# A change to a kernel

A Trainium2 kernel in raw Bass. Each change is traced through the code before it is run; then its result is given, and at the end why.

## The inputs

The reference program's inputs, by name, type and shape:

~~~text
L0_attn_x: float32 [16, 512, 128]
L0_attn_Wq: float32 [128, 128]
L0_attn_Wk: float32 [128, 128]
L0_attn_Wv: float32 [128, 128]
L0_attn_Wproj: float32 [128, 128]
L0_attn_lambda_q1: float32 [4]
L0_attn_lambda_k1: float32 [4]
L0_attn_lambda_q2: float32 [4]
L0_attn_lambda_k2: float32 [4]
L0_ffn_ln1_w: float32 [128]
L0_ffn_ln2_w: float32 [128]
L0_ffn_Wq: float32 [128, 128]
L0_ffn_Wk: float32 [128, 32]
L0_ffn_Wv: float32 [128, 32]
L0_ffn_Wo: float32 [128, 128]
L0_ffn_Wr: float32 [128, 8]
L0_ffn_Wg: float32 [8, 128, 256]
L0_ffn_Wu: float32 [8, 128, 256]
L0_ffn_Wd: float32 [8, 256, 128]
L1_attn_Wq: float32 [8, 128, 128]
L1_attn_bq: float32 [8, 128]
L1_attn_Wk: float32 [8, 128, 128]
L1_attn_bk: float32 [8, 128]
L1_attn_Wv: float32 [8, 128, 128]
L1_attn_bv: float32 [8, 128]
L1_attn_Wo: float32 [8, 128, 128]
L1_attn_bo: float32 [8, 128]
L1_attn_ln1_s: float32 [8, 128]
L1_attn_ln1_b: float32 [8, 128]
L1_attn_W1: float32 [8, 128, 512]
L1_attn_b1: float32 [8, 512]
L1_attn_W2: float32 [8, 512, 128]
L1_attn_b2: float32 [8, 128]
L1_attn_ln2_s: float32 [8, 128]
L1_attn_ln2_b: float32 [8, 128]
L1_ffn_fast_b: float32 [16, 16]
L1_ffn_w_fc: float32 [512, 128]
L1_ffn_w_proj: float32 [128, 512]
L1_ffn_u: float32 [512, 16]
L1_ffn_v: float32 [16, 128]
L1_ffn_gate: float32 []
~~~

## The kernel

This version passes the check below. Parts that the changes do not touch are left out, as marked.

~~~python
from contextlib import ExitStack
import concourse.bass as bass
from concourse import mybir
F32 = mybir.dt.float32
BF16 = mybir.dt.bfloat16
F32R = mybir.dt.float32r
ALU = mybir.AluOpType
ACT = mybir.ActivationFunctionType
AX = mybir.AxisListType
P = 128
SEQ = 512
NT = SEQ // P
# ... lines 13 to 20 left out
HEAD_COLS = 1280
# ... lines 22 to 32 left out
def tile_of(T, b, t):
    return T[:, ds(NT * b + t, 1), :].rearrange("p a d -> p (a d)")
def grouped_attention(nc, C, XT, H, G, T, R, NB):
    VD = 8
    KV = 4
    KR = 6 * HD
    RING = 5
    BUF = 3
    LATER = {0: (512, 384), 2: (896, 128), 1: (1024, 256)}
    KEPT = ((0, 4, 8, 12), (16, 13, 10, 7))
    FIRST = ((0,), (2,))
    SECOND = ((1,), (3,))
    AHEAD = 11
    ROWS_AT = (0, 3, 1, 2)
    LAST_MAX = 24 * NB - 1
    own = []
    with ExitStack() as ctx:
        def sb(name, shape, dt=F32):
            return ctx.enter_context(nc.sbuf_tensor("ga_" + name, shape, dt))
        def sem(name):
            own.append(nc.alloc_semaphore(name="ga_" + name))
            return own[-1]
        wout = sb("wout", [P, P])
        wq, wk, wv, rope, k_rope, pair_sum = (
# ... lines 57 to 71 left out
        qT = [G["q0"]] + [q12[:, k, :, :] for k in range(BUF - 1)]
        kT = [G["k0"]] + [k12[:, k, :, :] for k in range(BUF - 1)]
        V = [G["v0"]] + [v12[:, k, :, :, :] for k in range(BUF - 1)]
        PT = sb("PT", [P, RING, 20, P])
# ... lines 76 to 125 left out
        m_stored = sem("m_stored")
        q_loaded = sem("q_loaded")
        k_loaded = sem("k_loaded")
        m_loaded = sem("m_loaded")
        max_filled = sem("max_filled")
        max_taken = sem("max_taken")
        shift_ready = sem("shift_ready")
        m_turned = sem("m_turned")
        mT_copied = sem("mT_copied")
        scored = sem("scored")
        probs = sem("probs")
        av_ready = sem("av_ready")
        o_copied = sem("o_copied")
        o_turned = sem("o_turned")
        o_used = sem("o_used")
        y_ready = sem("y_ready")
        yT_filled = sem("yT_filled")
        yT_copied = sem("yT_copied")
        proj_filled = sem("proj_filled")
        sum_done = sem("sum_done")
        clipped = sem("clipped")
        squared = sem("squared")
# ... lines 148 to 162 left out
        def exists(c):
            return 0 <= c < NB
# ... lines 165 to 170 left out
        def pe_program(pe):
# ... lines 172 to 175 left out
            def turn_x(c):
                bank_free()
                pe.wait_ge(xn_ready, c)
                for t in range(NT):
                    last = pe.transpose(M[:, t * P:(t + 1) * P], xn[:, t, :], C["ident"][:, :])
                last.then_inc(xT_filled, 1)
                taken[0] = (xT_copied, c)
# ... lines 183 to 202 left out
            def project_v(c):
                bank_free()
                for t in range(NT):
                    last = pe.matmul(M[:, t * 32:(t + 1) * 32], xnT[:, t * P:(t + 1) * P], wv[:, :],
                                     start=(t == 0), stop=(t == NT - 1), skip_group_check=True)
                last.then_inc(v_filled, 1)
                taken[0] = (v_taken, c)
            def turn_max(c):
                bank_free()
                pe.wait_ge(shift_ready, c + 1)
                for t in range(NT):
                    last = pe.transpose(Mb[0:48, t * P:(t + 1) * P],
                                        mp[:, ROWS_AT[t], :, :, :].rearrange("p i j h -> p (i j h)"),
                                        C["identb"][:, :])
                last.then_inc(m_turned, 1)
                taken[0] = (mT_copied, c + 1)
# ... lines 219 to 226 left out
            def turn_y(p):
                bank_free()
                pe.wait_ge(y_ready, p + 1)
                for t in range(NT):
                    last = pe.transpose(M[:, t * P:(t + 1) * P], y[:, t, :],
                                        C["ident"][:, :])
                last.then_inc(yT_filled, 1)
                taken[0] = (yT_copied, p + 1)
            def project_out(p):
# ... lines 236 to 238 left out
                for t in range(NT):
                    last = pe.matmul(M[:, t * P:(t + 1) * P], yT[:, t * P:(t + 1) * P], wout[:, :],
                                     start=(t == 0), stop=(t == NT - 1), skip_group_check=True)
# ... lines 242 to 251 left out
            def route(r):
                bank_free()
                for t in range(NT):
                    last = pe.matmul(M[:, t * E:(t + 1) * E], hT[:, t * P:(t + 1) * P], wr[:, :],
                                     start=(t == 0), stop=(t == NT - 1), skip_group_check=True)
                last.then_inc(logits_filled, 1)
                taken[0] = (logits_taken, r + 1)
            def rank(r):
                bank_free()
                pe.wait_ge(sel_ready, r + 1)
                pe.matmul(M[:, 0:NT * E], matsb[:, 0, :], sel[:, :, :], start=True, stop=False,
                          skip_group_check=True)
                for t in range(1, NT):
                    pe.matmul(M[:, t * E:NT * E], matsb[:, 1, :], sel[:, 0:NT - t, :], start=False,
                              stop=False, skip_group_check=True)
                for t in range(NT):
                    last = pe.matmul(M[:, NT * E:NT * E + E], matsb[:, 1, :], sel[:, t, :],
                                     start=False, stop=(t == NT - 1), skip_group_check=True)
                last.then_inc(ranks_filled, 1)
                taken[0] = (ranks_taken, r + 1)
            def operands(n, i, height):
                pair, buf = n % 8, (n // 8) % BUF
                r = slice(64 * i, 64 * i + height)
                return qT[buf][r, pair, :], kT[buf][r, pair // 2, :]
            def mask(banks, turned):
                for half in range(2):
                    for i in range(2):
                        r = slice(64 * i, 64 * i + 64)
                        pe.matmul(banks[:, i, :].rearrange("p (a n) -> p a n", a=NT)[
                                      :, :, 64 * half:64 * half + 64],
                                  C["half_masks"][r, turned, half, :],
                                  C["identb"][r, r].unsqueeze(1).to_broadcast([64, NT, 64]),
                                  start=(half == 0), stop=False, skip_group_check=True)
            def score(n, part):
                u = 3 * n + part
                if n % 8 == 0 and part == 0:
                    pe.wait_ge(m_loaded, 32 * (n // 8 + 1))
                if n == 8 and part == 0:
                    pe.wait_ge(ones_loaded, 32)
                max_before = u + 3 * AHEAD - 2
                if max_before <= LAST_MAX:
                    pe.wait_ge(max_taken, max_before + 1)
                else:
                    pe.wait_ge(probs, u - 2)
                banks = score_banks(u)
                if part == 0:
                    mask(banks, 1)
                for j in ((0, 1, 2, 3), (0, 2), (1,))[part]:
                    for i in range(2):
                        q, k = operands(n, i, KR + 3)
                        bank = banks[:, i, :]
                        if part == 0:
                            o, cols, q0 = (3 - j if i else j) * P, P, j * P
                        else:
                            o, cols = LATER[j]
                            o, q0 = o - 512 * part, SEQ - cols
                        last = pe.matmul(bank[:, o:o + cols], k[:, j * P:(j + 1) * P],
                                         q[:, q0:q0 + cols], start=(part > 0),
                                         stop=(part > 0 or j == 3), skip_group_check=True)
                last.then_inc(scored, 1)
            def max_scores(n, part):
                u = 3 * n + part
                if n >= 8 and n % 8 == 0 and part == 0:
                    pe.wait_ge(q_loaded, 32 * (n // 8))
                    pe.wait_ge(k_loaded, 32 * (n // 8))
                score_before = u - 3 * AHEAD - 1
                if score_before >= 0:
                    pe.wait_ge(probs, score_before + 1)
                elif u >= 3:
                    pe.wait_ge(max_taken, u - 2)
                banks = max_banks(u)
                if part == 0:
                    mask(banks, 0)
                for a, o in ((0, 0), (2, P), (3, 2 * P), (1, 3 * P)) if part == 0 else (
                        (3, 0), (1, 3 * P)) if part == 1 else ((2, 0),):
                    for i in range(2):
                        q, k = operands(n, i, KR)
                        k0, cols = (a * P, P) if part == 0 else (0, a * P)
                        last = pe.matmul(banks[:, i, o:o + cols], q[:, a * P:(a + 1) * P],
                                         k[:, k0:k0 + cols], start=(part > 0),
                                         stop=(part > 0 or a == 1), skip_group_check=True)
                last.then_inc(max_filled, 1)
            def weigh(n, tiles):
                for j in tiles:
                    for c in range(4):
                        at = KEPT[c % 2][j]
                        last = pe.matmul(O[32 * c:32 * c + 32, j * P:SEQ],
                                         V[(n // 4) % BUF][:, j, n % 4, :],
                                         PT[:, (2 * n + c // 2) % RING, at:at + NT - j, :].rearrange(
                                             "p a q -> p (a q)"),
                                         start=(j == 0), stop=(j == 3), skip_group_check=True)
                return last
            def scan(m):
                for part in range(3):
                    max_scores(m, part)
            scan(0)
            scan(1)
            turn_x(1)
            scan(2)
            project_q(1)
            scan(3)
            project_qs(1)
            project_kk(1)
            for b in range(-1, NB + 1):
                p, c, c2, c3, r = b - 1, b + 1, b + 2, b + 3, b - 2
                for s in range(8):
                    n = 8 * b + s + 1
                    m = 8 * b + s + 1 + AHEAD
                    group = 4 * b + s // 2 - 1
                    attending, scanning = 0 <= n < 8 * NB, 0 <= m < 8 * NB and b > -2
                    weighing = 0 <= group < 4 * NB
                    if attending:
                        score(n, 0)
                    if scanning:
                        max_scores(m, 0)
                    if attending:
                        score(n, 1)
                    if s == 0 and exists(p):
                        turn_o(p, 2)
                    if s == 1 and exists(r):
                        turn_h(r)
                    if s == 2 and exists(p):
                        turn_o(p, 3)
                    if s == 3 and exists(r):
                        rank(r)
                    if s == 4 and exists(b):
                        turn_o(b, 0)
                    if s == 5 and exists(c):
                        turn_max(c)
                    if s == 6 and exists(b):
                        turn_o(b, 1)
                    if s == 7 and exists(c3):
                        project_qs(c3)
                    if weighing and s % 2 == 0:
                        pe.wait_ge(probs, 6 * group + 6)
                        if group:
                            pe.wait_ge(o_copied, group)
                        weigh(group, FIRST[0])
                    if weighing and s % 2 == 1:
                        weigh(group, SECOND[0])
                    if scanning:
                        max_scores(m, 1)
                    if attending:
                        score(n, 2)
                    if scanning:
                        max_scores(m, 2)
                    if s == 0 and exists(c2):
                        sum_k(c2)
                    if s == 1 and exists(r):
                        route(r)
                    if s == 2 and exists(c2):
                        project_v(c2)
                    if s == 3 and exists(p):
                        turn_y(p)
                    if s == 4 and exists(p):
                        project_out(p)
                    if s == 5 and exists(c3):
                        turn_x(c3)
                    if s == 6 and exists(c3):
                        project_q(c3)
                    if s == 7 and exists(c3):
                        project_kk(c3)
                    if weighing and s % 2 == 0:
                        weigh(group, FIRST[1])
                    if weighing and s % 2 == 1:
                        weigh(group, SECOND[1]).then_inc(av_ready, 1)
        def act_program(act):
            def copy_xT(c):
                act.wait_ge(xT_filled, c)
                if c > 1:
                    act.wait_ge(v_filled, c - 1)
                act.activation(xnT[:, :], M[:, :], ACT.Copy).then_inc(xT_copied, 1)
# ... lines 424 to 437 left out
            def copy_max(c):
                act.wait_ge(m_turned, c + 1)
                if c:
                    act.wait_ge(m_stored, 16 * c)
                act.activation(mT[:, :], Mb[0:48, 0:SEQ], ACT.Copy).then_inc(mT_copied, 1)
# ... lines 443 to 448 left out
            def copy_yT(p):
                act.wait_ge(yT_filled, p + 1)
                act.activation(yT[:, :], M[:, :], ACT.Copy).then_inc(yT_copied, 1)
# ... lines 452 to 464 left out
            def exponentials(n, part):
                u = 3 * n + part
                act.wait_ge(scored, u + 1)
                if part == 0 and n >= RING:
                    act.wait_ge(av_ready, (n - RING) // 2 + 1)
                pt, s = PT[:, n % RING, :, :], score_banks(u)
                def blocks(i, first, n):
                    return s[:, i, first * P:(first + n) * P].rearrange("p (a q) -> p a q", q=P)
                if part == 0:
                    act.activation(pt[:, 0:16, :].rearrange("p (a b) q -> p a b q", b=4)[:, :, 0, :],
                                   blocks(0, 0, 4), ACT.Exp, scale=SCALE)
                    last = act.activation(
                        pt[:, 7:19, :].rearrange("p (a b) q -> p a b q", b=3)[:, :, 0, :],
                        blocks(1, 0, 4), ACT.Exp, scale=SCALE)
                elif part == 1:
                    for i, at in ((0, 1), (1, 17)):
                        act.activation(pt[:, at:at + 3, :], blocks(i, 0, 3), ACT.Exp, scale=SCALE)
                    last = act.activation(pt[:, 9:12:2, :], s[:, :, 3 * P:4 * P], ACT.Exp, scale=SCALE)
                else:
                    last = act.activation(
                        pt[:, 2:20, :].rearrange("p (i a) q -> p i (a q)", i=2)[:, :, 3 * P:5 * P],
                        s[:, :, 0:2 * P], ACT.Exp, scale=SCALE)
                last.then_inc(probs, 1)
# ... lines 488 to 493 left out
            copy_xT(1)
            for b in range(-1, NB + 1):
                p, c, c2, c3, r = b - 1, b + 1, b + 2, b + 3, b - 2
                for s in range(8):
# ... lines 498 to 500 left out
                        copy_o(p, 2)
                    if s == 2 and exists(p):
                        copy_o(p, 3)
                    if s == 4 and exists(b):
                        copy_o(b, 0)
                    if s == 6 and exists(b):
                        copy_o(b, 1)
                    if attending:
                        exponentials(n, 0)
                    if s == 1 and exists(r):
                        copy_h(r)
                    if s == 5 and exists(c):
                        copy_max(c)
                    if attending:
                        exponentials(n, 1)
                        exponentials(n, 2)
                    if s == 0 and exists(c2):
                        copy_sum(c2)
                    if s == 2 and exists(c2):
                        copy_v(c2)
                    if s == 3 and exists(r):
                        ratios(r)
                    if s == 3 and exists(p):
                        copy_yT(p)
                    if s == 5 and exists(c3):
                        copy_xT(c3)
                    if s == 6 and 0 <= p < NB - 1:
                        squares(p)
        def pool_program(pool):
            def scales(c):
                pool.wait_ge(stats_ready, c)
                pool.tensor_tensor(rstd[:, 0, :], mv[:, c % 2, :, 1], C["ln_eps"][:, :], ALU.add)
                pool.drain()
                pool.tensor_tensor(rstd[:, 0, :], rstd[:, 0, :], C["half"][:, 0:NT], ALU.pow)
                pool.drain()
                pool.tensor_tensor(rstd[:, 1, :], mv[:, c % 2, :, 1], rstd[:, 0, :], ALU.mult)
                pool.drain()
                pool.tensor_tensor(rstd[:, 1, :], rstd[:, 1, :], rstd[:, 0, :], ALU.mult)
# ... lines 539 to 541 left out
                pool.tensor_tensor(rstd[:, 1, :], rstd[:, 1, :], C["half"][:, 0:NT], ALU.pow)
# ... lines 543 to 553 left out
                for t in range(NT):
                    last = pool.tensor_scalar(tile_of(H, c, t), tile_of(XT, c, t), mv[:, c % 2, t, 0:1],
                                              rstd[:, 0, t:t + 1], ALU.subtract, ALU.mult)
                last.then_inc(h_ready, 1)
            def first_residual():
                for t in range(NT):
                    last = pool.tensor_scalar(tile_of(H, 0, t), tile_of(XT, 0, t), G["mv0"][:, t, 0:1],
                                              G["rstd0"][:, 0, t:t + 1], ALU.subtract, ALU.mult)
                last.then_inc(h_ready, 1)
            def rotate(c):
                pool.wait_ge(sin_done, c)
                pool.tensor_tensor(rotA[:, :], rotA[:, :], rotB[:, :], ALU.add).then_inc(rotated, 1)
            def third_q(c):
                pool.wait_ge(q_two, c)
                pool.tensor_tensor(partsQ[:, 2, :], rotB[:, :], partsQ[:, 1, :], ALU.subtract
                                   ).then_inc(q_split, 1)
            def third_k(c):
                pool.wait_ge(k_two, c)
                pool.tensor_tensor(partsK[:, 2, :], restK[:, :], partsK[:, 1, :], ALU.subtract
                                   ).then_inc(k_split, 1)
            def clip(p):
                pool.wait_ge(sum_done, p + 1)
                h = H[:, 4 * p:4 * p + 4, :]
                pool.tensor_scalar(h, h, 100.0, -100.0, ALU.min, ALU.max).then_inc(clipped, 1)
            def make_rows(p):
# ... lines 579 to 581 left out
                pool.tensor_tensor(ss[:, :], ss[:, :], C["half"][:, 0:NT], ALU.pow)
# ... lines 583 to 616 left out
            pool.memset(v12[:, :, :, :, :], 0.0)
            pool.memset(blank[:, 0:P], 0.0)
            pool.memset(blank[:, P:P + 1], 2.0 * NTOK)
            pool.memset(blank[:, P + 1:ROW], 0.0)
            pool.memset(minus_one[:, :], -1.0)
            pool.drain()
            pool.memset(v12[:, :, :, :, VD:VD + 1], 1.0).then_inc(zeroed, 1)
            first_residual()
            residual(1)
            for b in range(-1, NB + 1):
                p, c2, c3, r = b - 1, b + 2, b + 3, b - 2
                for s in range(8):
                    if s == 0 and exists(c2):
                        rotate(c2)
                    if s == 1 and exists(c2):
                        third_q(c2)
                        third_k(c2)
                    if s == 3 and 2 <= c3 < NB:
                        scales(c3)
                        normalise(c3)
                    if s == 5 and 1 <= c3 < NB:
                        residual(c3)
                    if s == 5 and 0 <= p < NB - 1:
                        clip(p)
                    if s == 6 and 0 <= p < NB - 1:
                        make_rows(p)
# ... lines 643 to 646 left out
            for half in range(2):
                pool.wait_ge(scattered[half], 16 * 2 * NT * (NB // 2 - 1))
        def dve_program(v):
# ... lines 650 to 770 left out
            def place(r):
                v.wait_ge(ranks_filled, r + 1)
                v.tensor_tensor(pos[:, :, :], M[:, 0:NT * E].rearrange("p (t e) -> p t e", t=NT),
                                run[:, :].unsqueeze(1).to_broadcast([P, NT, E]), ALU.add)
                v.drain()
                v.tensor_tensor(run[:, :], run[:, :], M[:, NT * E:NT * E + E], ALU.add
                                ).then_inc(ranks_taken, 1)
                for j in range(2):
                    v.tensor_tensor(one[:, j, :, :], one[:, j, :, :], pos[:, :, :], ALU.mult)
                v.drain()
                v.tensor_reduce(slotf[:, :, :], one[:, :, :, :], AX.X, ALU.add)
                v.drain()
                if r >= 2:
                    v.wait_ge(scattered[r % 2], 16 * 2 * NT * (r // 2))
                v.tensor_copy(R["slot"][:, r % 2, :, :], slotf[:, :, :]).then_inc(slots_ready, 1)
            n, whole, below = (count[:, k, :] for k in range(3))
            used, plan = T["used"], T["plan"]
            def count_whole():
# ... lines 789 to 793 left out
                v.tensor_tensor(over[:, 0:16, :].rearrange("p k e -> p e k"),
                                n.unsqueeze(2).to_broadcast([P, E, 16]),
                                steps.unsqueeze(1).to_broadcast([P, E, 16]), ALU.is_ge)
# ... lines 797 to 828 left out
            def scan(m):
                for part in range(3):
                    take_max(m, part)
            measure(1)
            v.drain()
            measure(2)
            v.memset(bm[:, :, :], BIG)
            v.drain()
            scan(0)
            scan(1)
            centre(1)
            scan(2)
            cosines(1)
            scan(3)
            sines(1)
            rotate_k(1)
            v.wait_ge(w_loaded, 16 * 5)
            v.tensor_copy(run[:, :], first_row)
            v.tensor_copy(token[:, :], vecs[:, 88 + TILES:92 + TILES])
            v.tensor_scalar(wr[:, :], wr[:, :], ln2w[:, 0:1], None, ALU.mult)
            v.tensor_copy(matsb[:, :, :], mats[:, :, :])
            for b in range(-1, NB + 1):
                p, c, c2, c3, r = b - 1, b + 1, b + 2, b + 3, b - 2
                for s in range(8):
                    m = 8 * b + s + 1 + AHEAD
                    scanning = 0 <= m < 8 * NB and b > -2
                    if scanning:
                        take_max(m, 0)
                    if s == 0 and exists(p):
                        combine(p, 2)
                    if s == 2 and exists(p):
                        combine(p, 3)
                    if s == 3 and exists(r):
                        place(r)
                    if s == 4 and exists(b):
                        combine(b, 0)
                    if s == 6 and exists(b):
                        combine(b, 1)
                    if s == 7 and exists(c3):
                        sines(c3)
                    if scanning:
                        take_max(m, 1)
                    if scanning:
                        take_max(m, 2)
                    if s == 0 and exists(c2):
                        split_q(c2)
                    if s == 4 and exists(p):
                        add_out(p)
                    if s == 6 and exists(c3):
                        cosines(c3)
                    if s == 7 and exists(c3):
                        rotate_k(c3)
                    if s == 1 and exists(r):
                        take_logits(r)
                    if s == 1 and exists(c2):
                        split_k(c2)
                    if s == 2 and exists(r):
                        choose(r)
                    if s == 5 and 3 <= b + 4 < NB:
                        measure(b + 4)
                    if s == 3 and exists(c):
                        shift(c)
                    if s == 7 and b == NB - 1:
                        count_whole()
                    if s == 0 and b == NB:
                        plan_whole()
        def sp_program(sp):
            def store_q(c):
                sp.wait_ge(q_split, c)
                if c >= 3:
                    sp.wait_ge(q_loaded, 32 * (c - 2))
                sp.dma_start(stq[c % 2, :, 0:3, :], partsQ[:, 0:1, :].to_broadcast([P, 3, SEQ])
# ... lines 901 to 969 left out
def diff_attention(nc, C, XT, G, NB):
    VD = 16
    KR = 6 * HD
    RING = 6
# ... lines 974 to 979 left out
    with ExitStack() as ctx:
        def sb(name, shape, dt=F32):
            return ctx.enter_context(nc.sbuf_tensor("da_" + name, shape, dt))
        def sem(name):
            own.append(nc.alloc_semaphore(name="da_" + name))
            return own[-1]
# ... lines 986 to 1005 left out
        PT = sb("PT", [P, RING, 2, HEAD_COLS])
# ... lines 1007 to 1061 left out
        masked = sem("masked")
# ... lines 1063 to 1091 left out
        def pe_program(pe):
            def turn_x(c):
                pe.wait_ge(xn_ready, c + 1)
                if c >= 2:
                    pe.wait_ge(o_used, 4 * (c - 2) + 1)
                elif c == 1:
                    pe.wait_ge(cos_done[Q], 1)
                    pe.wait_ge(sq_ready[Q], 1)
                else:
                    pe.wait_ge(ident_loaded, 16)
                for t in range(NT):
                    last = pe.transpose(M[:, 0, t * P:(t + 1) * P], xn[:, t, :], C["ident"][:, :])
                last.then_inc(xT_filled, 1)
# ... lines 1105 to 1150 left out
            def project_v(c):
                if c:
                    pe.wait_ge(ss_taken[K], c + 1)
                for t in range(NT):
                    last = pe.matmul(lead(c, 4)[:, t * P:(t + 1) * P], xnT[:, t * P:(t + 1) * P], w[:, 4, :],
                                     start=(t == 0), stop=(t == NT - 1), skip_group_check=True)
# ... lines 1157 to 1191 left out
            def turn_y(p):
                pe.wait_ge(y_ready, p + 1)
                if p + 2 < NB:
                    pe.wait_ge(v_taken, p + 3)
                elif p + 2 == NB:
                    pe.wait_ge(g_sum_copied, 1)
                for t in range(NT):
                    last = pe.transpose(M[:, 1, t * P:(t + 1) * P], y[:, t, :], C["ident"][:, :])
                last.then_inc(yT_filled, 1)
            def project_out(p):
# ... lines 1202 to 1204 left out
                for t in range(NT):
                    last = pe.matmul(M[:, 1, t * P:(t + 1) * P], yT[:, t * P:(t + 1) * P], wout[:, :],
                                     start=(t == 0), stop=(t == NT - 1), skip_group_check=True)
# ... lines 1208 to 1227 left out
            def g_project_v():
                pe.wait_ge(o_used, 4 * (NB - 2) + 4)
                for t in range(NT):
                    last = pe.matmul(M[:, 0, t * 32:(t + 1) * 32], xnT[:, t * P:(t + 1) * P],
                                     G["wv"][:, :], start=(t == 0), stop=(t == NT - 1),
                                     skip_group_check=True)
# ... lines 1234 to 1237 left out
            def score_diagonal(n):
# ... lines 1239 to 1248 left out
                for j in range(NT):
                    t = slice(j * P, (j + 1) * P)
                    pe.matmul(SX[:, 0, t], ka[:, t], qa[:, t], start=True, stop=True,
                              skip_group_check=True)
                    last = pe.matmul(SX[:, 1, t], kb[:, t], qb[:, t], start=True, stop=True,
                                     skip_group_check=True)
                last.then_inc(x_ready, 1)
            def score_later(n):
# ... lines 1257 to 1262 left out
                pe.matmul(SY[:, 1, 0:256], ka[:, P:2 * P], qa[:, 2 * P:SEQ], start=True, stop=True,
                          skip_group_check=True).then_inc(shared_half, 1)
                pe.matmul(SY[:, 2, 0:384], kb[:, 0:P], qb[:, P:SEQ], start=True, stop=True,
                          skip_group_check=True)
                pe.matmul(SY[:, 0, 0:384], ka[:, 0:P], qa[:, P:SEQ], start=True, stop=True,
                          skip_group_check=True)
                pe.matmul(SY[:, 2, 384:512], kb[:, 2 * P:3 * P], qb[:, 3 * P:SEQ], start=True,
                          stop=True, skip_group_check=True)
                pe.matmul(SY[:, 0, 384:512], ka[:, 2 * P:3 * P], qa[:, 3 * P:SEQ], start=True,
                          stop=True, skip_group_check=True)
                pe.wait_ge(shared_half, n + 1)
                pe.matmul(SY[:, 1, 256:512], kb[:, P:2 * P], qb[:, 2 * P:SEQ], start=True, stop=True,
                          skip_group_check=True).then_inc(y_scored, 1)
            def weigh(n, rounds):
                for r in rounds:
                    j, off = r // 2, r % 2
                    for c in range(4):
                        if off:
                            o, cols = later(c % 2)[j]
                        else:
                            o, cols = j * P, P
                        q0 = SEQ - cols if off else j * P
                        last = pe.matmul(O[32 * c:32 * c + 32, q0:q0 + cols],
                                         V[:, (n // 4) % 2, j, 2 * (n % 4) + c % 2, :],
                                         PT[:, (2 * n + c // 2) % RING, c % 2, o:o + cols],
                                         start=(r == 1), stop=(r == 6), skip_group_check=True)
                return last
            turn_x(0)
# ... lines 1291 to 1297 left out
            turn_x(1)
# ... lines 1299 to 1304 left out
            for b in range(NB + 1):
                p, c, c2 = b - 1, b + 1, b + 2
                tail, now, then, next_but_one = b >= 1, b < NB, c < NB, c2 < NB
                for m in range(8):
                    n = 8 * b + m + 1
                    group = 4 * b + m // 2 - 1
                    weighing = 0 <= group < 4 * NB
# ... lines 1312 to 1330 left out
                    if m == 4 and tail:
                        turn_y(p)
# ... lines 1333 to 1336 left out
                    if m == 5 and c2 <= NB:
                        turn_x(c2)
# ... lines 1339 to 1350 left out
                    if weighing and m % 2 == 0:
                        pe.wait_ge(probs_y, 2 * group + 2)
                        if group:
                            pe.wait_ge(o_copied, group)
                        weigh(group, EARLY[0] + EARLY[1])
                    if weighing and m % 2 == 1:
                        pe.wait_ge(masked, 2 * group + 2)
                        weigh(group, DIAG[0] + DIAG[1]).then_inc(av_ready, 1)
        def act_program(act):
            def copy_xT(c):
                act.wait_ge(xT_filled, c + 1)
                if c:
                    act.wait_ge(v_filled, c)
                act.activation(xnT[:, :], M[:, 0, :], ACT.Copy).then_inc(xT_copied, 1)
# ... lines 1365 to 1385 left out
            def copy_yT(p):
                act.wait_ge(yT_filled, p + 1)
                act.activation(yT[:, :], M[:, 1, :], ACT.Copy).then_inc(yT_copied, 1)
# ... lines 1389 to 1398 left out
            def exp_diagonal(n):
                act.wait_ge(x_ready, n + 1)
                if n >= RING:
                    act.wait_ge(av_ready, (n - RING) // 2 + 1)
                act.activation(PT[:, n % RING, :, 0:512], SX[:, :, :], ACT.Exp, scale=SCALE
                               ).then_inc(probs_x, 1)
            def exp_later(n):
                act.wait_ge(y_scored, n + 1)
                act.activation(PT[:, n % RING, :, 512:HEAD_COLS],
# ... lines 1408 to 1411 left out
            copy_xT(0)
# ... lines 1413 to 1417 left out
            copy_xT(1)
# ... lines 1419 to 1424 left out
            for b in range(NB + 1):
                p, c, c2 = b - 1, b + 1, b + 2
                tail, then, next_but_one = b >= 1, c < NB, c2 < NB
                for m in range(8):
# ... lines 1429 to 1447 left out
                    if m == 4 and tail:
                        copy_yT(p)
                    if m == 5 and c2 <= NB:
                        copy_xT(c2)
        def pool_program(pool):
            def rsqrt_stats(c):
# ... lines 1454 to 1456 left out
                pool.tensor_tensor(rstd[:, :], rstd[:, :], C["half"][:, 0:NT], ALU.pow
# ... lines 1458 to 1474 left out
            def mask(n):
                pool.wait_ge(probs_x, n + 1)
                d = PT[:, n % RING, :, 0:512].rearrange("p i (j q) -> p i j q", j=NT)
                pool.affine_select(d, d, [[0, 2], [0, NT], [1, P]], ALU.is_ge, 0.0, base=0,
                                   channel_multiplier=-1).then_inc(masked, 1)
            def g_scales():
# ... lines 1481 to 1484 left out
                pool.tensor_tensor(rstd0, rstd0, C["half"][:, 0:NT], ALU.pow)
# ... lines 1486 to 1492 left out
                pool.tensor_tensor(both, both, C["half"][:, 0:NT], ALU.pow)
# ... lines 1494 to 1513 left out
            mask(0)
            split_sq(1, Q)
            for b in range(NB):
                c, c2 = b + 1, b + 2
                for m in range(8):
                    n = 8 * b + m + 1
                    if n < 8 * NB:
                        mask(n)
# ... lines 1522 to 1539 left out
        def dve_program(v):
# ... lines 1541 to 1657 left out
            v.memset(C["half"][:, :], -0.5)
# ... lines 1659 to 1691 left out
            v.tensor_copy(C["half_masks"][:, :, :, :], masks[:, :, :, :])
# ... lines 1693 to 1750 left out
        def sp_program(sp):
# ... lines 1752 to 1774 left out
            def load(c, x, dram, T, half):
                if half == 0:
# ... lines 1777 to 1779 left out
                for e in range(2):
                    sp.dma_start(
                        T[64 * e:64 * e + KR, c % 2, 4 * half:4 * half + 4, :],
                        dram[c % 2].rearrange("(p e d) s n -> e (d s) p n", e=2, d=HD)[e][
                            :, 4 * half:4 * half + 4, :]
                    ).then_inc(loaded[x][half], 16)
# ... lines 1786 to 1830 left out
            for e in range(2):
                sp.dma_start(G["q0"][64 * e:64 * e + KR, :, :],
# ... lines 1833 to 1858 left out
def expert_tiles(nc, C, H, K, R, W, NBLK, NB):
# ... lines 1860 to 1870 left out
    with ExitStack() as ctx:
        def sb(name, shape, dt=F32):
            return ctx.enter_context(nc.sbuf_tensor("moe_" + name, shape, dt))
        def ps(name, shape, dt=F32):
            return ctx.enter_context(nc.psum_tensor("moe_" + name, shape, dt))
        def sem(name):
            own.append(nc.alloc_semaphore(name="moe_" + name))
            return own[-1]
# ... lines 1879 to 1945 left out
        def pe_program(pe):
# ... lines 1947 to 1953 left out
            def gate_up(j, f):
                s = j % 2
                cols = slice(f * P, (f + 1) * P)
# ... lines 1957 to 1961 left out
                for k in range(2):
                    for part in range(2):
                        pe.matmul(GU[:, f, k, :], wp[:, s, part, k, cols], xT[:, s, 0, :],
# ... lines 1965 to 1967 left out
                for k in range(2):
                    last = pe.matmul(GU[:, f, k, :], wp[:, s, 0, k, cols], xT[:, s, 1, :],
                                     start=False, stop=True)
                last.then_inc(gu_filled, 1)
            def down(j):
# ... lines 1973 to 1975 left out
                for t in range(NT):
                    for f in range(FC):
                        last = pe.matmul(D[:, j % 2, t * P:(t + 1) * P],
# ... lines 1979 to 1981 left out
                                         skip_group_check=True)
# ... lines 1983 to 1989 left out
            def route():
                pe.wait_ge(h_copied, 1)
                for t in range(NT):
                    last = pe.matmul(T[:, t * E:(t + 1) * E], K["hT"][:, t * P:(t + 1) * P],
                                     K["wr"][:, :], start=(t == 0), stop=(t == NT - 1),
                                     skip_group_check=True)
                last.then_inc(logits_filled, 1)
            def rank():
                before, ones, sel = K["matsb"][:, 0, :], K["matsb"][:, 1, :], K["sel"]
                pe.wait_ge(logits_taken, 1)
                pe.wait_ge(sel_ready, 1)
                pe.matmul(T[:, 0:NT * E], before, sel[:, :, :], start=True, stop=False,
                          skip_group_check=True)
                for t in range(1, NT):
                    pe.matmul(T[:, t * E:NT * E], ones, sel[:, 0:NT - t, :], start=False,
                              stop=False, skip_group_check=True)
                for t in range(NT):
                    last = pe.matmul(T[:, NT * E:NT * E + E], ones, sel[:, t, :], start=False,
                                     stop=(t == NT - 1), skip_group_check=True)
                last.then_inc(ranks_filled, 1)
            def ternary(k):
# ... lines 2011 to 2015 left out
                if k == 3:
                    pe.wait_ge(fv_copied, 1)
                    for t in range(KC):
                        last = pe.matmul(T[:, t * P:(t + 1) * P], W["uT"][:, t * P:(t + 1) * P],
                                         W["fv"][:, :], start=(t == 0), stop=(t == KC - 1),
                                         skip_group_check=True)
# ... lines 2022 to 2036 left out
            for j in range(TILES):
# ... lines 2038 to 2047 left out
                if j == 2:
                    rank()
# ... lines 2050 to 2117 left out
        def dve_program(v):
# ... lines 2119 to 2238 left out
            def place():
                pos, run, one, slotf = (K[n] for n in ("pos", "run", "one", "slotf"))
                v.wait_ge(ranks_filled, 1)
                v.tensor_tensor(pos[:, :, :], T[:, 0:NT * E].rearrange("p (t e) -> p t e", t=NT),
                                run[:, :].unsqueeze(1).to_broadcast([P, NT, E]), ALU.add)
                v.drain()
                v.tensor_tensor(run[:, :], run[:, :], T[:, NT * E:NT * E + E], ALU.add
                                ).then_inc(ranks_taken, 1)
                for j in range(2):
                    v.tensor_tensor(one[:, j, :, :], one[:, j, :, :], pos[:, :, :], ALU.mult)
                v.drain()
                v.tensor_reduce(slotf[:, :, :], one[:, :, :, :], AX.X, ALU.add)
                v.drain()
                v.tensor_copy(slot[:, new, :, :], slotf[:, :, :]).then_inc(slots_ready, 1)
                v.tensor_copy(R["pads"][:, :], run[:, :]).then_inc(pads_ready, 1)
# ... lines 2254 to 2308 left out
            for j in range(TILES):
# ... lines 2310 to 2322 left out
                if j == 2:
                    place()
# ... lines 2325 to 2327 left out
        def pool_program(pool):
# ... lines 2329 to 2331 left out
            def make_rows():
# ... lines 2333 to 2336 left out
                pool.tensor_tensor(ss[:, :], ss[:, :], C["half"][:, 0:NT], ALU.pow)
# ... lines 2338 to 2382 left out
        def sp_program(sp):
# ... lines 2384 to 2415 left out
            for j in range(TILES):
                if j + XR == WHOLE:
                    sp.wait_ge(plan_ready, 1)
                    sp.wait_ge(padded, 16 * E)
                    for half in range(2):
                        sp.wait_ge(scattered[half], 16 * 2 * NT)
# ... lines 2422 to 2443 left out
def collect(nc, C, XT, H, XC, R, L, NB):
# ... lines 2445 to 2447 left out
    with ExitStack() as ctx:
        def sb(name, shape, dt=F32):
            return ctx.enter_context(nc.sbuf_tensor("tc_" + name, shape, dt))
        def sem(name):
            own.append(nc.alloc_semaphore(name="tc_" + name))
            return own[-1]
# ... lines 2454 to 2471 left out
        def pe_program(pe):
# ... lines 2473 to 2481 left out
            def turn_x(b):
                pe.wait_ge(xn_ready, b + 1)
                if b >= 2:
                    pe.wait_ge(x_copied, b - 1)
                for t in range(NT):
                    last = pe.transpose(M[:, b % 2, t * P:(t + 1) * P], xn[:, b % 2, t, :],
                                        C["ident"][:, :])
                last.then_inc(x_turned, 1)
            for b in range(AR):
                add_experts(b)
            for b in range(NB):
                if b + AR < NB:
                    add_experts(b + AR)
                turn_x(b)
# ... lines 2496 to 2513 left out
        def pool_program(pool):
# ... lines 2515 to 2518 left out
            def scales(u):
# ... lines 2520 to 2526 left out
                pool.tensor_tensor(r, r, C["half"][:, 0:NT].unsqueeze(1).to_broadcast([P, 2, NT]),
# ... lines 2528 to 2590 left out
def ternary_weights(nc, ctx):
    def sb(name, shape, dt=F32):
        return ctx.enter_context(nc.sbuf_tensor("ff_" + name, shape, dt))
# ... lines 2594 to 2607 left out
def ternary_stage(nc, C, XT, XC, W, NB):
# ... lines 2609 to 2612 left out
    with ExitStack() as ctx:
        def sb(name, shape, dt=F32):
            return ctx.enter_context(nc.sbuf_tensor("ff_" + name, shape, dt))
        def ps(name, shape, dt=F32):
            return ctx.enter_context(nc.psum_tensor("ff_" + name, shape, dt))
        def sem(name):
            return C["sems"].enter_context(nc.semaphore("ff_" + name))
# ... lines 2620 to 2647 left out
        def pe_program(pe):
# ... lines 2649 to 2677 left out
            def down(b):
# ... lines 2679 to 2682 left out
                for t in range(NT):
                    for k in range(KC):
                        last = pe.matmul(Y[:, b % 2, t * P:(t + 1) * P],
                                         r2[:, b % 2, k, t * P:(t + 1) * P], wprT[:, k, :],
                                         start=(t == 0 and k == 0), stop=(k == KC - 1),
                                         skip_group_check=True)
# ... lines 2689 to 2699 left out
        def act_program(act):
            def copy_xT(c):
                act.wait_ge(xT_filled, c - 1)
                act.wait_ge(h_filled, KC * (c - 1))
                act.activation(xT[:, c % 2, 0, :], M[:, :], ACT.Copy).then_inc(xT_high_ready, 1)
            for b in range(NB):
# ... lines 2706 to 2712 left out
                if 2 <= b + 1 < NB:
                    copy_xT(b + 1)
        def pool_program(pool):
            def rsqrt_stats(c):
# ... lines 2717 to 2720 left out
                pool.tensor_tensor(rstd[:, c % 2, :], rstd[:, c % 2, :], C["half"][:, 0:NT],
# ... lines 2722 to 2797 left out
def block_weights(nc, ctx, sems, NBLK):
    def sb(name, shape, dt=F32):
        return ctx.enter_context(nc.sbuf_tensor("lb_" + name, shape, dt))
# ... lines 2801 to 2806 left out
def load_block(sp, C, R, L, k, before=None):
# ... lines 2808 to 2815 left out
def linear_blocks(nc, C, R, XT, XC, xT, L, NBLK, NB):
# ... lines 2817 to 2819 left out
    with ExitStack() as ctx:
        def sb(name, shape, dt=F32):
            return ctx.enter_context(nc.sbuf_tensor("lb_" + name, shape, dt))
        def ps(name, shape, dt=F32):
            return ctx.enter_context(nc.psum_tensor("lb_" + name, shape, dt))
        def sem(name):
            return C["sems"].enter_context(nc.semaphore("lb_" + name))
# ... lines 2827 to 3147 left out
        def pool_program(pool):
            def rsqrt_stats(i, ready, mv, out, done):
# ... lines 3150 to 3152 left out
                pool.tensor_tensor(out[:, :], out[:, :], C["half"][:, 0:NT], ALU.pow
# ... lines 3154 to 3195 left out
            def rsqrt_back(c):
# ... lines 3197 to 3199 left out
                pool.tensor_tensor(back_rstd[:, c, :], back_rstd[:, c, :], C["half"][:, 0:NT], ALU.pow
# ... lines 3201 to 3321 left out
def layer_stack_kernel(nc, C):
    NB, NBLK = C["x_dram"].shape[0], C["bqkv_dram"].shape[0]
    NTILES = NB * NT
    with ExitStack() as sems, ExitStack() as ctx:
        def sb(name, shape, dt=F32):
            return ctx.enter_context(nc.sbuf_tensor(name, shape, dt))
        C = dict(C, sems=sems)
# ... lines 3329 to 3331 left out
        half = sb("half", [P, NT])
        G = {"wq": sb("g_wq", [P, 2, P]), "wk": sb("g_wk", [P, 64]), "wv": sb("g_wv", [P, 32]),
             "lnw": sb("g_lnw", [P, 1]), "rope": sb("g_rope", [P, 2, SEQ]),
             "k_rope": sb("g_k_rope", [64, SEQ]), "pair_sum": sb("g_pair_sum", [64, 32]),
             "ones": sb("g_ones", [3, SEQ], BF16), "q0": sb("g_q0", [P, 8, SEQ], BF16),
# ... lines 3337 to 3349 left out
        C = dict(C, ident=ident, identb=identb, half=half, ln_eps=ln_eps, rms_eps=rms_eps, iota8=iota8)
        with ExitStack() as actx:
            half_masks = actx.enter_context(nc.sbuf_tensor("half_masks", [P, 2, 2, P], BF16))
            A = dict(C, half_masks=half_masks)
            diff_attention(nc, A, XT, G, NB)
            H = actx.enter_context(nc.sbuf_tensor("H", [P, NTILES, P], F32))
            def held(name, shape, dt=F32):
                return actx.enter_context(nc.sbuf_tensor(name, shape, dt))
# ... lines 3358 to 3443 left out
    C, feed = {"lambda_init": 0.8 - 0.6 * float(np.exp(-0.3))}, {}
# ... lines 3445 to 3453 left out
~~~

## The check

Each version is built for the chip and then run in the instruction-level simulator with its race detector on. The run must end, and the outputs must be finite and agree with the reference within bounds. A version can fail by a data race, a semaphore race, a deadlock, NaN or inf, wrong values, a read of memory that it has not written, or a refusal by the build. The simulator fills memory that was never written with NaN and refuses most reads of bytes that still belong to an earlier tile. The race detector takes semaphore waits and drains, with what follows from them, as order. Queue order serves between TensorE's matmuls and transposes, except in the row-tile case below; on another engine it does not order a compute instruction's write after an earlier compute instruction's read, whatever the distance. It also counts as data races, when nothing orders them, two engines on one PSUM bank and 32-partition quadrant, reads included; two matmuls from different row tiles of one tiling mode into one bank and quadrant; and two Pool instructions in which different Q7 cores both read or both write the same 16 partitions, the cores being counted from each operand's start partition. A wait on an engine's compute instruction covers its earlier compute instructions. Most reads of SBUF or PSUM bytes last written under another tensor's name are refused, padding included.

## Change 1, to the kernel above

~~~diff
--- before.py
+++ after.py
@@ -134,6 +134,7 @@
         mT_copied = sem("mT_copied")
         scored = sem("scored")
         probs = sem("probs")
+        masked = sem("masked")
         av_ready = sem("av_ready")
         o_copied = sem("o_copied")
         o_turned = sem("o_turned")
@@ -273,13 +274,13 @@
                 pair, buf = n % 8, (n // 8) % BUF
                 r = slice(64 * i, 64 * i + height)
                 return qT[buf][r, pair, :], kT[buf][r, pair // 2, :]
-            def mask(banks, turned):
+            def mask(banks):
                 for half in range(2):
                     for i in range(2):
                         r = slice(64 * i, 64 * i + 64)
                         pe.matmul(banks[:, i, :].rearrange("p (a n) -> p a n", a=NT)[
                                       :, :, 64 * half:64 * half + 64],
-                                  C["half_masks"][r, turned, half, :],
+                                  C["half_masks"][r, 0, half, :],
                                   C["identb"][r, r].unsqueeze(1).to_broadcast([64, NT, 64]),
                                   start=(half == 0), stop=False, skip_group_check=True)
             def score(n, part):
@@ -294,8 +295,6 @@
                 else:
                     pe.wait_ge(probs, u - 2)
                 banks = score_banks(u)
-                if part == 0:
-                    mask(banks, 1)
                 for j in ((0, 1, 2, 3), (0, 2), (1,))[part]:
                     for i in range(2):
                         q, k = operands(n, i, KR + 3)
@@ -306,8 +305,8 @@
                             o, cols = LATER[j]
                             o, q0 = o - 512 * part, SEQ - cols
                         last = pe.matmul(bank[:, o:o + cols], k[:, j * P:(j + 1) * P],
-                                         q[:, q0:q0 + cols], start=(part > 0),
-                                         stop=(part > 0 or j == 3), skip_group_check=True)
+                                         q[:, q0:q0 + cols], start=True, stop=True,
+                                         skip_group_check=True)
                 last.then_inc(scored, 1)
             def max_scores(n, part):
                 u = 3 * n + part
@@ -321,7 +320,7 @@
                     pe.wait_ge(max_taken, u - 2)
                 banks = max_banks(u)
                 if part == 0:
-                    mask(banks, 0)
+                    mask(banks)
                 for a, o in ((0, 0), (2, P), (3, 2 * P), (1, 3 * P)) if part == 0 else (
                         (3, 0), (1, 3 * P)) if part == 1 else ((2, 0),):
                     for i in range(2):
@@ -384,6 +383,7 @@
                         project_qs(c3)
                     if weighing and s % 2 == 0:
                         pe.wait_ge(probs, 6 * group + 6)
+                        pe.wait_ge(masked, 2 * group + 2)
                         if group:
                             pe.wait_ge(o_copied, group)
                         weigh(group, FIRST[0])
@@ -563,6 +563,14 @@
             def rotate(c):
                 pool.wait_ge(sin_done, c)
                 pool.tensor_tensor(rotA[:, :], rotA[:, :], rotB[:, :], ALU.add).then_inc(rotated, 1)
+            def mask(n):
+                pool.wait_ge(probs, 3 * n + 1)
+                pt = PT[:, n % RING, :, :]
+                for d in (pt[:, 0:16, :].rearrange("p (a b) q -> p a b q", b=4)[:, :, 0, :],
+                          pt[:, 7:19, :].rearrange("p (a b) q -> p a b q", b=3)[:, :, 0, :]):
+                    last = pool.affine_select(d, d, [[0, NT], [1, P]], ALU.is_ge, 0.0, base=0,
+                                              channel_multiplier=-1)
+                last.then_inc(masked, 1)
             def third_q(c):
                 pool.wait_ge(q_two, c)
                 pool.tensor_tensor(partsQ[:, 2, :], rotB[:, :], partsQ[:, 1, :], ALU.subtract
@@ -626,8 +634,11 @@
             for b in range(-1, NB + 1):
                 p, c2, c3, r = b - 1, b + 2, b + 3, b - 2
                 for s in range(8):
+                    n = 8 * b + s + 1
                     if s == 0 and exists(c2):
                         rotate(c2)
+                    if 0 <= n < 8 * NB:
+                        mask(n)
                     if s == 1 and exists(c2):
                         third_q(c2)
                         third_k(c2)
~~~

### Trace

1. The diff, in order.
- `masked = sem("masked")` adds a semaphore to `own`.
- PE `mask` loses `turned` and uses `half_masks` index 0.
- `score` no longer calls `mask(banks, 1)`.
- Score matmuls become `start=True, stop=True` in every part.
- `max_scores` calls `mask(banks)`.
- PE adds `pe.wait_ge(masked, 2 * group + 2)` before the first `weigh` of a group.
- Pool gains `mask(n)`: it waits on `probs`, runs two in-place `affine_select`s on `PT`, and increments `masked`.
- The Pool loop gains `n = 8 * b + s + 1` and `mask(n)` between `rotate` and `third_q`.

2. PE `mask` and `max_scores`. The old call was `mask(banks, 0)` and the index is now fixed at 0, so the same operands are used. The accumulation in the max banks still begins with `start=(half == 0)` and continues with `start=False` in part 0. Nothing changes there.

3. Score matmuls with `start=True`. Does one clear another's partial sum? In part 0, j = 0..3 writes for i=0 columns 0, 128, 256, 384, and for i=1 columns 384, 256, 128, 0. Each 128-column block gets exactly one matmul. The Trainium skill's PSUM page says `first_mm` clears written bits over the bank, not data, and overwrites its own output. No block is added to later, so cleared bits cost nothing. Parts 1 and 2 already had `start=True`. The row tiles are partitions 0:51 and 64:115, each i writing its own `banks[:, i, :]`, so removing the mask matmuls creates no new bank pairing. The waits before `banks = score_banks(u)` remain.

4. Which `PT` blocks are diagonal? ACT part 0 writes `pt[:, 0:16, :]` with b=4, index 0: slots 0, 4, 8, 12 from i=0 blocks 0..3. It writes `pt[:, 7:19, :]` with b=3, index 0: slots 7, 10, 13, 16 from i=1 blocks 0..3, which are j = 3, 2, 1, 0. `KEPT` is (0,4,8,12) and (16,13,10,7), which agrees. Pool `mask` takes the same two views, each [128, 4, 128].

5. Direction of the select. Stationary `k[:, j*P:(j+1)*P]` puts keys on output partitions; queries are columns. The pattern `[[0, NT], [1, P]]`, base 0, channel multiplier -1 gives q - k; `is_ge` keeps q >= k and fills 0.0 elsewhere. That is causal, and the pattern's counts 4 and 128 match the view. The zero step over the four blocks is right for both orders, since every block is diagonal. `diff_attention` uses the same form on its F32 `PT`, with partition start 0; this one is F32 in SBUF as well, so Pool touches no PSUM.

6. Can unmasked exponentials overflow? The shift is taken from causal maxima only, so a key after the query may exceed it. Overflow needs a scaled excess of about 88. The inputs are layer-normalised and SCALE multiplies the difference; the weights' size is not printed. `affine_select` replaces rather than multiplies, so an excess value would not enter `weigh`. A small residual risk stays.

7. Pool against ACT on `PT`. `pool.wait_ge(probs, 3 * n + 1)` is met by part 0's last activation, and that wait covers the earlier one. Parts 1 and 2 of the same pair of heads may run meanwhile. Part 1 writes slots 1-3, 17-19, 9 and 11. Part 2 views 2:20 as two runs of nine; blocks 3 and 4 of each are slots 5, 6 and 14, 15. None of 0, 4, 7, 8, 10, 12, 13, 16 is among them. Disjoint bytes.

8. Pool against PE. Group 0 reads pairs 0 and 1 and waits for `masked` >= 2; mask(0) and mask(1) give exactly 2. Group 5 waits for 12, meaning pairs 0..11. The last, group 4NB-1, waits for 8NB, the number of pairs. The increment sits on the second select, and a wait on it covers the first. FIRST[1], SECOND[0] and SECOND[1] come later on the same PE queue.

9. Ring reuse: may ACT overwrite a block before Pool is done with it? Pair 5 waits for `av_ready` >= 1, incremented after group 0, whose first weigh followed `masked` >= 2. Pair 5 reuses pair 0. Pair 6 also waits for 1 and reuses pair 1. Pair 7 waits for 2, group 1, masks through pair 3, and reuses pair 2. Closed through PE.

10. Pool neighbours. The two selects touch different slots, and every operand starts at partition 0, so each core keeps its own 16 partitions. The preceding `rotate` and following `third_q` use other tensors. The drains in `scales` stay in place.

11. Is there a cycle through Pool's queue? At b=-1 only s=7 gives n=0, after `rotate(1)`, `third_q(1)` and `residual(2)`. At PE slot s (even), the weigh needs masks through pair 8b+s-1, which is Pool slot s-2. So, through `masked`, Pool work at an odd slot x holds PE only from slot x+3, and even-slot work after the mask only from x+4.
- `rotate(c2)` before slot 0's mask waits for `sines` of the previous block's slot 7, fed by `project_qs` in that slot. PE slot 2 depends on it; no cycle.
- `third_k` at slot 1 waits for DVE `split_k` in slot 1, behind `take_logits`, fed by `route` in PE slot 1. PE needs it by slot 4.
- `clip` at slot 5 waits for `add_out`, fed by `project_out` at PE slot 4; through `masked`, PE next waits behind it at the following slot 0.
- `make_rows` at slot 6 follows `clip`; ACT's `squares` is in slot 6 and, through `masked`, PE is held only from the following slot 2.

12. The reverse: does a mask delay Pool work that its own exponentials need? Mask at slot s needs ACT slot s, hence PE score in slot s and `av_ready` from PE slot s-1 at the latest. `third_q` at slot 1 feeds the loads wanted by `max_scores` with m=8(b+2) at slot 4. `normalise` at slot 3 feeds `turn_x` at slot 5. `clip` at slot 5 feeds `squares` at slot 6. Each consumer lies later than the mask's own needs. The placement lines 643 to 646 are left out; that Pool work follows the slot's mask and nothing printed makes it need a later PE slot.

13. Semaphore soundness. `masked` rises only from Pool and `probs` only from ACT, in order, so no wait can be met by a different engine's increment. `masked` is in `own` beside the others; how `own` is released is left out. Its name is `ga_masked`, distinct from `da_masked`.

14. Weighing. The riskiest new access is Pool's in-place write of `PT`, closed by `pe.wait_ge(masked, 2 * group + 2)` for the reader and by ACT's `av_ready` wait for the next writer. Overflow and unseen Pool waits are the remaining doubts. The forecast is a pass.

Verdict before the run: it passes the check (chance of passing: 86 in 100).

### Result

The version produced NaN or inf.

~~~text
NonfiniteError: dt.float32@ga_S_set:[[3072, 128], [1, 512]]_acted has 345 nonfinite elements, 0.52642822265625%
~~~

## Trying a fix

Step 6 left this open as a small residual risk. The 345 nonfinite elements are 0.526% of 128 x 512, the size of `blocks(i, 0, 4)` in part 0, and `_acted` likely marks the `ACT.Exp` result. Removing `mask(banks, 1)` exposed future keys; Pool zeroes them only afterwards. Their exponent needs a bound on ACT.

~~~diff
--- before.py
+++ after.py
@@ -472,9 +472,11 @@
                     return s[:, i, first * P:(first + n) * P].rearrange("p (a q) -> p a q", q=P)
                 if part == 0:
-                    act.activation(pt[:, 0:16, :].rearrange("p (a b) q -> p a b q", b=4)[:, :, 0, :],
-                                   blocks(0, 0, 4), ACT.Exp, scale=SCALE)
-                    last = act.activation(
-                        pt[:, 7:19, :].rearrange("p (a b) q -> p a b q", b=3)[:, :, 0, :],
-                        blocks(1, 0, 4), ACT.Exp, scale=SCALE)
+                    diagonals = (pt[:, 0:16, :].rearrange("p (a b) q -> p a b q", b=4)[:, :, 0, :],
+                                 pt[:, 7:19, :].rearrange("p (a b) q -> p a b q", b=3)[:, :, 0, :])
+                    for i, d in enumerate(diagonals):
+                        act.activation(d, blocks(i, 0, 4), ACT.Relu, scale=-SCALE)
+                    act.drain()
+                    for d in diagonals:
+                        last = act.activation(d, d, ACT.Exp, scale=-1.0)
                 elif part == 1:
                     for i, at in ((0, 1), (1, 17)):
~~~

`Relu` of `-SCALE` times the score, then `Exp` with scale -1, gives exp(min(SCALE * score, 0)), so no diagonal value exceeds 1. Causal scores should already be at most about zero after the shift, whose code is partly left out, so clamping should cost only rounding. The drain orders the in-place read, `av_ready` guards the first write and `probs` rises after the last. Remaining risks are a shift that is not an upper bound, and a fault in Pool's order that the NaN or inf stop hid. Chance of passing: 82 in 100.

The patched version passed the check.

The run confirms that the bounded diagonal exponentials pass, with the Pool select kept; the patched version was not run on a chip. This cures the overflow. It keeps what the change set out to do, since `score` still issues no mask matmuls, but it adds work on ACT: each pair of heads now takes four diagonal activations and a drain where two activations stood. "Their exponent needs a bound on ACT" is too narrow: any bound ahead of `ACT.Exp` serves. That the shift bounds the causal scores leans on left-out lines.

## Why change 1 failed

The shift bounds an exponential only over the keys that its maximum covered. In `max_scores` the maxima are taken after `mask(banks, 0)`, so over causal keys. That follows from the kernel's arithmetic, and here the check counted inf in the exponential's own result as a failure. Before the change `mask(banks, 1)` protected these lines. On a chip the overflow would arise too; whether the select then discards it cleanly is not settled here.

The trace in hindsight. Step 6 reached the place and dismissed it, resting on "an excess value would not enter `weigh`". That answers only for the final output, while the failure class covers inf on the way. Step 14 still listed overflow among the doubts, but it carried the error on by forecasting a pass.

Step 6 also leaned on layer-normalised inputs and SCALE, which bound nothing without the weights. The printed code pointed the other way: this kernel spends a whole scan on `max_scores` and adds shift rows, while `diff_attention` prints `ACT.Exp` with a select after it and no such scan among its printed lines. Copying the late select from there, as step 5 did for its form, carries no assurance about magnitude.

The slot, semaphore and ring counts in steps 4 and 7 to 9 recount correctly. The patched version keeps the Pool mask and its waits, and its pass bears out that ordering.

To carry over. When masking moves from before an exponential to after it, check whether the subtracted maximum covers the entries no longer masked. If it covers only the allowed ones, and nothing else shown bounds the excess, treat overflow in the exponential itself as the fault, even if a later select overwrites the value, and bound the exponent first.
